# Batched graph layers with several neighbour aggregations over adjacency matrices

A Trainium2 kernel in raw Bass, and a series of changes to it. Each change is traced through the code, then its result is given.

The kernel handles 64 graphs of 128 nodes in NG = 8 turns of G = 8 graphs each. Every engine has its own order string of named steps; `pipeline` walks it trip by trip, and a step marked `@lag` works in trip `number` on turn `number + lag`, so several turns are in flight at once. Steps are ordered across engines only by semaphores: `given(t)` is the count that a producer has reached after turn t, and `before(...)` holds a rewrite until a reader of an earlier turn is done. Work done once, such as degrees, logarithms and tables, is placed in the orders as `pre` steps of turn 0, and most chains inside one engine go through `own`, which signals and waits on `chain_dve` or `chain_pool`. After the fast turns a flag read by `nc.values_load` decides whether the general orders run under `nc.If`.

## The inputs

The reference program's inputs, by name, type and shape:

~~~text
x: float32 [64, 128, 64]
adj: float32 [64, 128, 128]
nodemask: bool [64, 128]
L0_gnn_W_pre: float32 [128, 64]
L0_gnn_b_pre: float32 [64]
L0_gnn_W_post: float32 [832, 64]
L0_gnn_b_post: float32 [64]
L1_gnn_weight: float32 [64, 64]
L1_gnn_bias: float32 [64]
L2_gnn_W1: float32 [64, 128]
L2_gnn_b1: float32 [128]
L2_gnn_W2: float32 [128, 64]
L2_gnn_b2: float32 [64]
~~~

## The kernel

This version passes the check below. Parts that the changes do not touch are left out, as marked.

~~~python
from contextlib import ExitStack
import numpy as np
import concourse.bass as bass
from concourse import mybir
ALU = mybir.AluOpType
ACT = mybir.ActivationFunctionType
AX = mybir.AxisListType
F32 = mybir.dt.float32
BF16 = mybir.dt.bfloat16
I32 = mybir.dt.int32
U8 = mybir.dt.uint8
B, N, D, H = 64, 128, 64, 128
G = 8
NG = B // G
PAIRS = G // 2
C = G * D
LN_EPS = 1e-5
PNA_EPS = 1e-5
AVG_D_LOG = 4.86
DILATE_ABOVE = 10.0
TAUS = (0.25, 0.5, 0.75)
QUANTILE_WEIGHTS = (0.25, 0.5, 0.25)
NEG_BIG = 1.0e9
EMPTY = 2.0 ** 30
HUGE = 3.0e38
ROUND = 8388608.0
FLT_MAX = 3.4028234e38
MEMBER = 128.0
# ... lines 29 to 37 left out
RANKS = int(np.ceil(max(TAUS) * (K2 - 1))) + 1
INV, RATIO, AMP, ATT, RDEN, MASK, RDEN1 = range(7)
NF = 7
ROWW = 3 * NF + 1
KEEP = 3
ROWKEEP = 4
NETWORK = (
# ... lines 45 to 76 left out
    def __init__(self, n):
        self.n = n
        self.fast = n < NG
        self.g = n % NG
        self.blocks = range(1 if self.fast else 4)
    def dil(self, b=None):
        if self.fast:
            return self.n + 1
        return NG + 4 * (self.n - NG) + (3 if b is None else b) + 1
TENSOR_ORDER = """
    g0:3@-1 g0:4@-1 g0:5@-1 g0:6@-1 g0:7@-1 p2@-1 wr:0@-2 cr@-1 mt@-1 kc@0 yl:0@-1 kb@0 yl:1@-1 yr@0 wr:1@-2
    xt@0 b1@-1 wr:2@-2 b2@-1 wr:3@-2 ap@0 wr:4@-2 pre:0@0 wr:5@-2 qp@0 wr:6@-2 b3@-1 wr:7@-2 wr:8@-2 sm@0 ss@0
    g2:0@-1 c2@-2 g2:1@-1 c3@-2 g2:2@-1 p1@0 g2:3@-1 c6@-2 dt@0 va@0 g0:0@0 g0:1@0 g0:2@0"""
SCALAR_ORDER = """
    k2@-1 sd@-1 sg@-1 mts@-1 rank@0 n0q@-1 ysb@0 n0r@-1 b1e@-1 n1q@-1 xs@0 n1r@-1 adj@0 pre:0@0 xh@-1 qo@0 kn@0
    b3e@-1 e2:0@-1 c2e@-2 e2:1@-1 ac@0 n2q@-2 e2:2@-1 n2r@-2 k1@0 e2:3@-1 dtc@0 e0:0@0 e0:1@0 e0:2@0 n3q@-2
    pre:1@0 e0:3@0 e0:4@0 e0:5@0 n3r@-2 e0:6@0 e0:7@0 vt@0"""
VECTOR_ORDER = """
    kcn@0 so:38-43@-2 ys:0@-1 so:43-47@-2 zf:0@-1 so:47-58@-2 P@0 ys:1@-1 so:58-62@-2 zf:1@-1 so:62-65@-2 n0d@-1
    h2:0-1@-1 n0x@-1 so:65-68@-2 wg:0-1@-2 nb@0 wg:1-2@-2 h2:1-2@-1 wg:2-3@-2 z1@-1 h2:2-3@-1 pre:0@0 wg:3-4@-2
    n1d@-1 pre:1@0 wg:4-5@-2 n1x@-1 h2:3-4@-1 wg:5-6@-2 pre:2@0 wg:6-7@-2 h2:4-8@-1 wg:7-9@-2 h2:8-11@-1 ag@-2
    ng@0 rw@0 pre:3@0 em@0 mp@0 z2@-2 cm@1 n2d@-2 n2x@-2 me@0 dr@0 pre:4@0 h0:0-13@0 va2@0 so:0-10@-1 z3@-2
    so:10-15@-1 pre:5@0 so:15-20@-1 n3d@-2 so:20-33@-1 tr@0 n3x@-2 so:33-38@-1"""
GPSIMD_ORDER = """
    we@0 yy:0@0 yy:1@0 pre:1@1 pre:2@1 pb@1 sc@-2 pre:3@-1 p2p@0 p0@1 rp@1 sk@1 pre:0@2 ov@-2 se@1 xr@-1"""
SYNC_ORDER = """
    lr@-1 lc@-1 lx@-1"""
def adj_kernel(nc, x_nat, adj_rows, adj_cols, node_mask, wpack, wrows, out):
    with ExitStack() as ctx:
        def sb(name, shape, dt=F32):
            return ctx.enter_context(nc.sbuf_tensor(name, shape, dt))
        def sem(name):
            return ctx.enter_context(nc.semaphore(name))
        PG = [ctx.enter_context(nc.psum_tensor(f"ring{k}", [128, 512], F32)) for k in range(2)]
        PT = ctx.enter_context(nc.psum_tensor("relab", [128, 1024], F32))
        PQ = ctx.enter_context(nc.psum_tensor("pna", [128, 1024], F32))
        PZ = ctx.enter_context(nc.psum_tensor("rest", [128, 1024], F32))
# ... lines 114 to 165 left out
        R = sb("R", [128, G, N])
# ... lines 167 to 173 left out
        P = sb("P", [128, G, N])
# ... lines 175 to 202 left out
        QQ = sb("QQ", [128, G, 2, D])
# ... lines 204 to 242 left out
        bias_in = sem("bias_in")
        deg_in = [sem(f"deg_in{k}") for k in range(4)]
        made = sem("made")
        logs_in, logs, rows_in, rows_ok = (sem(n) for n in ("logs_in", "logs", "rows_in", "rows_ok"))
        wdve, vps, wok = sem("wdve"), sem("vps"), sem("wok")
        over_a, over_b, over_c = (sem(f"over_{k}") for k in "abc")
        r_in, c_in, xn_in, stored = sem("r_in"), sem("c_in"), sem("xn_in"), sem("stored")
        names = """cm kc_ps kcN gt kb_ps rank P Pb y_ps ysb nbY ap_ps adjP maskP sm_ps keyN dcol rowP skips
            p1_ps key1 selfT drop dt_ps dts va_ps validT p2_ps key2 cr_ps sgnT ovs
            xT_ps xTs qp_ps qh qs pS parts0p parts0 rp s_ps acs asq mean we vv std mT_ps mTs emp hot0 g0_ps slot0 mx
            yl_ps ys yy zf sq0 rd0 sd0 x1 ax_ps AxT z1_ps z1 sq1 rd1 sd1 x2 xT2_ps xT2 xh parts2
            hot2 g2_ps slot2 w_ps weighed o2T hT_ps hT y2_ps z2 sq2 rd2 sd2 x3 z3_ps xr z3 sq3 rd3 sd3 xo
            pick row_ps below below_ps gen_ps gmax gagg agT_ps cntN chain_dve chain_pool chain_act""".split()
        s = {n: sem(n) for n in names}
        def given(t, per=1, k=None):
            return t.n * per + (per if k is None else k)
        def before(eng, name, t, back=1, per=1, k=None):
            if t.fast and t.n >= back:
                eng.wait_ge(s[name], (t.n - back) * per + (per if k is None else k))
        def flat(ap):
            return ap.rearrange("p g d -> p (g d)")
        def bank(ps, k):
            return ps[:, k * 512:(k + 1) * 512]
        def parse(order):
# ... lines 267 to 272 left out
        def pipeline(order, part):
            todo = parse(order)
            low, high = min(x[2] for x in todo), max(x[2] for x in todo)
            for number in range(-high, NG - low):
                for name, which, lag in todo:
                    if 0 <= number + lag < NG:
                        part[name](Turn(number + lag), *which)
        ring, fills = {}, []
        def count_fill(kind, per, ended):
            def note(t, k):
                for j in range(2 if kind != "w" else 1):
                    at = 2 * k + j if kind != "w" else k
                    ring[kind, t.n, at] = (len(fills) % 2, fills[-2] if len(fills) > 1 else None)
                    fills.append((ended, t.n * per + at + 1))
# ... lines 287 to 290 left out
        def sync_steps(sp):
            def lr(t):
                before(sp, "y_ps", t)
                sp.dma_start(R[:, :, :], adj_rows[:, t.g * G:(t.g + 1) * G, :]).then_inc(r_in, 16)
            def lc(t):
                before(sp, "ap_ps", t)
                before(sp, "nbY", t)
                sp.dma_start(Cc[:, :, :], adj_cols[:, t.g * G:(t.g + 1) * G, :]).then_inc(c_in, 16)
            def lx(t):
                before(sp, "xT_ps", t)
                sp.dma_start(xn[:, :, :], x_nat[:, t.g * G:(t.g + 1) * G, :]).then_inc(xn_in, 16)
            return dict(lr=lr, lc=lc, lx=lx)
        CHUNK = 16
# ... lines 304 to 306 left out
        FIRST, OTHERS = slice(0, CHUNK), slice(CHUNK, B)
# ... lines 308 to 319 left out
            def later(load):
                return lambda t: load(t) if t.n else None
            pipeline(SYNC_ORDER, {n: later(f) for n, f in part.items()})
            sp.wait_ge(stored, 16 * B)
        def tensor_steps(pe):
            mm = nc.tensor.matmul
            def add(*a, **k):
                return mm(*a, start=False, stop=True, skip_group_check=True, **k)
            def new(*a, **k):
                return mm(*a, start=True, stop=True, skip_group_check=True, **k)
            def cols(ps, g, n=N):
                return ps[:, g * n:(g + 1) * n]
# ... lines 332 to 345 left out
            def yr(t):
                pe.wait_ge(s["P"], given(t))
                pe.wait_ge(r_in, 16 * given(t))
                for g in range(G):
                    last = new(cols(PT, g), R[:, g, :], P[:, g, :])
                last.then_inc(s["y_ps"], 1)
            def ap(t):
                pe.wait_ge(s["ysb"], given(t))
                for g in range(G):
                    last = new(cols(PT, g), P[:, g, :], Ysb[:, g, :])
                last.then_inc(s["ap_ps"], 1)
# ... lines 357 to 375 left out
            def places(of, signal):
                for h in range(2):
                    last = new(bank(PT, h), umx[:, 1:129], flat(of[:, 4 * h:4 * h + 4, :]))
                last.then_inc(s[signal], 1)
            def p1(t):
                pe.wait_ge(s["maskP"], given(t))
                pe.wait_ge(s["dcol"], t.dil(0))
                pe.wait_ge(s["rowP"], given(t))
                places(maskP, "p1_ps")
# ... lines 385 to 400 left out
            def p2(t):
                pe.wait_ge(s["validT"], given(t))
                pe.wait_ge(made, 4)
                places(validT, "p2_ps")
# ... lines 405 to 428 left out
            def ss(t):
                pe.wait_ge(s["qs"], given(t))
                pe.wait_ge(s["pS"], given(t))
                for g in range(G):
                    last = new(cols(PQ, g), adjP[t.n % KEEP][:, g, :], QQ[:, g, :, :].rearrange("p k d -> p (k d)"))
                last.then_inc(s["s_ps"], 1)
            def mt(t):
                pe.wait_ge(s["acs"], given(t))
                pe.wait_ge(s["mean"], given(t))
                pe.wait_ge(s["std"], given(t))
                for g in range(G):
                    last = nc.tensor.transpose(cols(PQ, g), m4[:, g, :, :].rearrange("p k d -> p (k d)"), ident[:, :])
                last.then_inc(s["mT_ps"], 1)
            def g0(t, g):
                if g == 0:
                    pe.wait_ge(s["parts0"], given(t))
                    pe.wait_ge(s["emp"], given(t))
                    pe.wait_ge(wok, 2)
                for j, (lo, hi, slots_in) in enumerate(((0, SPLIT0, 4), (SPLIT0, W0, K0))):
                    which, last = ring["g0", t.n, 2 * g + j]
                    if last:
                        pe.wait_ge(s[last[0]], last[1])
                    new(PG[which][:, 0:hi - lo], rowsel[:, g, :], emp[:, lo:hi])
                    pe.wait_ge(s["hot0"], given(t, K0, slots_in))
                    for part in range(3):
                        done = add(PG[which][:, 0:hi - lo], parts0[:, g, part, :, :].rearrange("p k d -> p (k d)"),
                                   hot[:, g, lo:hi])
                    done.then_inc(s["g0_ps"], 1)
            def yl(t, h):
                pe.wait_ge(s["mTs"], given(t))
                pe.wait_ge(s["mx"], given(t))
                if h:
                    pe.wait_ge(s["zf"], given(t, 2, h))
                for c in (2 * h, 2 * h + 1):
                    both = bank(PQ, c % 2).rearrange("p (a w) -> p a w", a=2)[:, :, 0:3 * D]
                    new(both, rows3[:, :], biasb[:, 1, 0:6 * D].rearrange("p (a w) -> p a w", a=2))
                    add(both, xT[:, c, :], bdx[:, :, :])
                    for a in range(2):
                        add(both[:, a, :], mT[:, 2 * c + a, :, :].rearrange("p k d -> p (k d)"), flat(raw[:, 3:6, :]))
                        last = add(both[:, a, :], mxT[:, 2 * c + a, :], wmm[:, :])
                last.then_inc(s["yl_ps"], 1)
            def b1(t):
                pe.wait_ge(s["x1"], given(t))
                pe.wait_ge(s["adjP"], given(t))
                pe.wait_ge(wok, 1)
                before(pe, "z3", t, 2)
                for g in range(G):
                    a, c = g % 2, g // 2
                    last = new(PZ[64 * a:64 * a + 64, c * N:(c + 1) * N], x1[:, g, :], adjP[t.n % KEEP][:, g, :])
                last.then_inc(s["ax_ps"], 1)
            def b2(t):
                pe.wait_ge(s["AxT"], given(t))
                new(bank(PZ, 1), rows3[:, :], biasb[:, 2, :])
                for c in range(PAIRS):
                    last = add(PZ[:, 512 + c * N:512 + (c + 1) * N], AxT[:, c, :], bdw[:, :, :])
                last.then_inc(s["z1_ps"], 1)
            def b3(t):
                pe.wait_ge(s["x2"], given(t))
                for c in range(PAIRS):
                    last = nc.tensor.transpose(cols(PZ, c), flat(x2[t.n % 2][:, 2 * c:2 * c + 2, :]), ident[:, :])
                last.then_inc(s["xT2_ps"], 1)
            def g2(t, c):
                if c == 0:
                    pe.wait_ge(s["parts2"], given(t))
                for j, (lo, hi, slots_in) in enumerate(((0, SPLIT2, 3), (SPLIT2, W2, K2))):
                    which, last = ring["g2", t.n, 2 * c + j]
# ... lines 495 to 505 left out
                    done.then_inc(s["g2_ps"], 1)
            def wr(t, r):
                pe.wait_ge(s["sgnT"], given(t))
                pe.wait_ge(wok, 3)
                which, last = ring["w", t.n, r]
                if last:
# ... lines 512 to 528 left out
            def c6(t):
                pe.wait_ge(s["x3"], given(t))
                for g in range(G):
                    last = new(PZ[:, 512 + g * D:512 + (g + 1) * D], adjP[t.n % KEEP][:, g, :], x3[:, g, :])
                last.then_inc(s["z3_ps"], 1)
# ... lines 534 to 571 left out
            def pre(t, k):
                if t.n == 0:
                    pe.wait_ge(wdve, 1)
                    nc.tensor.matmul(PZ[:, 0:3 * D], wat, flat(raw[:, 6:9, :]), start=True, stop=True).then_inc(vps, 1)
# ... lines 576 to 579 left out
        def scalar_steps(act):
            A = nc.scalar.activation
# ... lines 582 to 590 left out
            def ysb(t):
                act.wait_ge(s["y_ps"], given(t))
                act.wait_ge(s["cm"], given(t))
                A(flat(Ysb[:, :, :]), PT[:, :], ACT.Copy).then_inc(s["ysb"], 1)
            def adj(t):
                act.wait_ge(s["ap_ps"], given(t))
                before(act, "z3_ps", t, KEEP)
                A(flat(adjP[t.n % KEEP][:, :, :]), PT[:, :], ACT.Copy).then_inc(s["adjP"], 1)
# ... lines 599 to 606 left out
            def k1(t):
                act.wait_ge(s["p1_ps"], given(t))
                before(act, "hot0", t, 1, K0)
                A(flat(key1[:, :, :]), PT[:, :], ACT.Relu, bias=not_member[:, 0:1]).then_inc(s["key1"], 1)
            def dtc(t, b=0):
                act.wait_ge(s["dt_ps"], t.dil(b))
                if not b:
                    before(act, "va_ps", t)
                A(flat(dts[:, b, :, :]), PT[:, 0:256], ACT.Copy, scale=-1.0).then_inc(s["dts"], 1)
            def vt(t):
                act.wait_ge(s["va_ps"], given(t))
                before(act, "cr_ps", t)
                A(flat(validT[:, :, :]), PT[:, :], ACT.Relu).then_inc(s["validT"], 1)
            def k2(t):
                act.wait_ge(s["p2_ps"], given(t))
                before(act, "hot2", t, 2, K2)
                A(flat(key2[t.n % 2][:, :, :]), PT[:, :], ACT.Relu, bias=not_member[:, 0:1]).then_inc(s["key2"], 1)
            def sg(t):
# ... lines 625 to 629 left out
                A(flat(sgnT[t.n % KEEP][:, :, :]), PT[0:32, 0:512], ACT.Sign,
                  bias=step_at[:, 0:1]).then_inc(s["sgnT"], 1)
            def xs(t):
                act.wait_ge(s["xT_ps"], given(t))
                before(act, "yl_ps", t, 1, 2)
                A(flat(xT[:, :, :]), PQ[:, 0:512], ACT.Copy).then_inc(s["xTs"], 1)
            def qo(t):
                both = PQ[:, :].rearrange("p (c k w) -> p c k w", c=PAIRS, k=2)
                def paired(ap):
                    return ap.rearrange("p (c a) d -> p c a d", c=PAIRS)
                def split(ap):
                    return ap.rearrange("p c (a d) -> p c a d", a=2)
                q, p = split(both[:, :, 0, :]), split(both[:, :, 1, :])
                act.wait_ge(s["qp_ps"], given(t))
                before(act, "yl_ps", t, 1, 2)
                before(act, "g0_ps", t, 1, 2 * G)
                before(act, "we", t)
                A(paired(QQ[:, :, 0, :]), q, ACT.Copy)
                A(paired(parts0[:, :, 0, 0, :]), q, ACT.Copy).then_inc(s["qh"], 1)
                A(paired(QQ[:, :, 1, :]), q, ACT.Square).then_inc(s["qs"], 1)
                A(paired(pS[:, :, :]), p, ACT.Copy).then_inc(s["pS"], 1)
            def ac(t):
                act.wait_ge(s["s_ps"], given(t))
                act.wait_ge(s["rowP"], given(t))
                act.wait_ge(s["parts0p"], given(t))
                for g in range(G):
                    last = A(QQ[:, g, :, :].rearrange("p k d -> p (k d)"), PQ[:, g * N:(g + 1) * N], ACT.Copy,
                             scale=rowP[t.n % ROWKEEP][:, g, INV:INV + 1])
                last.then_inc(s["acs"], 1)
                act.wait_ge(s["acs"], given(t))
                before(act, "rd1", t)
                A(sqF[:, :, :], QQ[:, :, 0, :], ACT.Square).then_inc(s["asq"], 1)
            def sd(t):
                act.wait_ge(s["vv"], given(t))
                before(act, "mT_ps", t)
                A(m4[:, :, 1, :], wv[:, :, :], ACT.Sqrt, bias=eps[:, 0:1]).then_inc(s["std"], 1)
            def mts(t):
                act.wait_ge(s["mT_ps"], given(t))
                act.wait_ge(s["we"], given(t))
                A(mT[:, :, :, :].rearrange("p g k d -> p (g k d)"), PQ[:, :], ACT.Copy).then_inc(s["mTs"], 1)
            def e0(t, g):
                if g == 0:
                    act.wait_ge(logs_in, 2)
                    before(act, "yl_ps", t, 1, 2)
                for j, (lo, hi) in enumerate(((0, SPLIT0), (SPLIT0, W0))):
                    act.wait_ge(s["g0_ps"], given(t, 2 * G, 2 * g + j + 1))
                    A(slot0[:, g, lo:hi], PG[ring["g0", t.n, 2 * g + j][0]][:, 0:hi - lo],
                      ACT.Copy).then_inc(s["slot0"], 1)
            def e2(t, c):
                if c == 0:
                    act.wait_ge(logs_in, 2)
                    before(act, "o2T", t)
                for j, (lo, hi) in enumerate(((0, SPLIT2), (SPLIT2, W2))):
                    act.wait_ge(s["g2_ps"], given(t, 2 * PAIRS, 2 * c + j + 1))
                    A(slot2[:, c, lo:hi], PG[ring["g2", t.n, 2 * c + j][0]][:, 0:hi - lo],
                      ACT.Copy).then_inc(s["slot2"], 1)
            def square(t, sq, z, ready, signal):
                act.wait_ge(s[ready[0]], ready[1])
                A(sq[:, :, :], z[:, :, :], ACT.Square).then_inc(s[signal], 1)
            def root(t, st, summed, signal):
                act.wait_ge(s[summed], given(t))
                A(st[:, 1, :], st[:, 0, :], ACT.Sqrt, bias=eps[:, 1:2], scale=1.0 / D).then_inc(s[signal], 1)
            def n0q(t):
                act.wait_ge(s["vv"], given(t))
                square(t, sqF, zF, ("zf", given(t, 2)), "sq0")
            def n0r(t):
                root(t, stF, "rd0", "sd0")
            def n1q(t):
                square(t, sqF, zF, ("z1", given(t)), "sq1")
            def n1r(t):
                root(t, stF, "rd1", "sd1")
            def n2q(t):
                before(act, "rd3", t)
                square(t, sqB, zB, ("z2", given(t)), "sq2")
            def n2r(t):
                root(t, stB, "rd2", "sd2")
            def n3q(t):
                square(t, sqB, zB, ("z3", given(t)), "sq3")
            def n3r(t):
                root(t, stB, "rd3", "sd3")
            def b1e(t):
                act.wait_ge(s["ax_ps"], given(t))
                before(act, "z1_ps", t)
                A(flat(AxT[:, :, :]), PZ[:, 0:512], ACT.Copy).then_inc(s["AxT"], 1)
            def b3e(t):
                act.wait_ge(s["xT2_ps"], given(t))
                before(act, "hT_ps", t, 2)
                A(flat(x2T[t.n % 2][:, :, :]), PZ[:, 0:512], ACT.Copy).then_inc(s["xT2"], 1)
            def xh(t):
                act.wait_ge(s["x2"], given(t))
                before(act, "g2_ps", t, 1, 2 * PAIRS)
                A(parts2[:, :, 0, :], x2[t.n % 2][:, :, :], ACT.Copy).then_inc(s["xh"], 1)
            def c2e(t):
                act.wait_ge(s["hT_ps"], given(t))
                before(act, "y2_ps", t)
                A(hT[:, :, :, :].rearrange("p a c n -> p (a c n)"), PZ[:, :], ACT.Relu,
                  bias=b1t).then_inc(s["hT"], 1)
# ... lines 727 to 731 left out
            def logarithm(graphs, number):
                act.wait_ge(logs_in, number)
                nc.scalar.activation(rtmp[:, 1, graphs], rtmp[:, 0, graphs], ACT.Ln).then_inc(logs, 1)
            def pre(t, k):
                if t.n == 0:
                    logarithm((FIRST, OTHERS)[k], k + 1)
            act.wait_ge(made, 3)
            pipeline(SCALAR_ORDER, dict(part, pre=pre))
        def gpsimd_steps(pool):
            V = nc.gpsimd
            count = [0]
            def own(ins):
                count[0] += 1
                ins.then_inc(s["chain_pool"], 1)
                pool.wait_ge(s["chain_pool"], count[0])
# ... lines 747 to 801 left out
                own(V.tensor_tensor(low, src, at[0], ALU.subtract))
                own(V.tensor_copy(at[1], low))
                own(V.tensor_tensor(low, low, at[1], ALU.subtract))
                own(V.tensor_copy(at[2], low))
                pool.sem_inc(rows_ok, 1)
            def parts(whole, dst):
                own(V.tensor_tensor(rest[:, :, :], whole, dst(0), ALU.subtract))
                own(V.tensor_copy(dst(1), rest[:, :, :]))
                own(V.tensor_tensor(rest[:, :, :], rest[:, :, :], dst(1), ALU.subtract))
                own(V.tensor_copy(dst(2), rest[:, :, :]))
            def factor(t, which):
                return rowP[t.n % ROWKEEP][:, :, which:which + 1].broadcast_to([128, G, D])
            def pb(t):
                pool.wait_ge(s["P"], given(t))
                before(pool, "va_ps", t)
                V.tensor_copy(flat(Pb[:, :, :]), flat(P[:, :, :])).then_inc(s["Pb"], 1)
            def se(t):
                pool.wait_ge(s["p1_ps"], given(t))
                V.affine_select(out=selfT[:, :, :], in_=maskP[:, :, :], compare_op=ALU.not_equal, fill=1.0, base=0,
                                pattern=[[0, G], [-1, N]], channel_multiplier=1).then_inc(s["selfT"], 1)
            def sk(t, b=0):
                pool.wait_ge(s["dcol"], t.dil(b))
                if t.dil(b) > 1:
# ... lines 825 to 829 left out
                own(V.tensor_scalar(skp[:, 0, :], skp[:, 1, :], -ROUND, None, ALU.add))
                own(V.tensor_tensor(skp[:, 2, :], skp[:, 2, :], on, ALU.mult))
                own(V.tensor_tensor(skp[:, 3, :], skp[:, 0, :], skp[:, 2, :], ALU.mult))
                own(V.tensor_tensor(skp[:, 4, :], skp[:, 3, :], skp[:, 2, :], ALU.add))
                own(V.tensor_scalar(skp[:, 4, :], skp[:, 4, :], -1.0, None, ALU.add))
                V.tensor_tensor(skp[:, 5, :], skp[:, 4, :], skp[:, 3, :], ALU.add).then_inc(s["skips"], 1)
            def p0(t):
                pool.wait_ge(s["qh"], given(t))
                before(pool, "g0_ps", t, 1, 2 * G)
                parts(QQ[:, :, 0, :], lambda k: parts0[:, :, k, 0, :])
                pool.sem_inc(s["parts0p"], 1)
            def rpd(t):
                pool.wait_ge(s["pS"], given(t))
                pool.wait_ge(s["rowP"], given(t))
                before(pool, "mean", t)
                ins = V.tensor_tensor(rp[:, :, :], pS[:, :, :], factor(t, RATIO), ALU.mult)
                ins.then_inc(s["rp"], 1)
                pool.wait_ge(s["rp"], given(t))
                own(V.tensor_tensor(pS[:, :, :], pS[:, :, :], rp[:, :, :], ALU.subtract))
            def we(t):
                pool.wait_ge(s["mean"], given(t))
                before(pool, "std", t)
                own(V.tensor_tensor(wv[:, :, :], m4[:, :, 0, :], QQ[:, :, 0, :], ALU.add))
                own(V.tensor_tensor(wv[:, :, :], wv[:, :, :], pS[:, :, :], ALU.mult))
                V.tensor_tensor(wv[:, :, :], wv[:, :, :], QQ[:, :, 1, :], ALU.add).then_inc(s["we"], 1)
            def yy_(t, h):
                pool.wait_ge(s["ys"], given(t, 2, h + 1))
                if t.n or h:
                    pool.wait_ge(s["zf"], given(t, 2, h))
                V.tensor_tensor(yy[:, :, :], ys[:, :, 0, :], ys[:, :, 1, :], ALU.add).then_inc(s["yy"], 1)
            def p2p(t):
                pool.wait_ge(s["xh"], given(t))
                before(pool, "g2_ps", t, 1, 2 * PAIRS)
                parts(x2[t.n % 2][:, :, :], lambda k: parts2[:, :, k, :])
                pool.sem_inc(s["parts2"], 1)
            def ov(t):
                pool.wait_ge(s["sgnT"], given(t))
                if t.n:
                    pool.wait_ge(s["ovs"], t.n)
                V.tensor_tensor(flat(ovs[:, :, :]), flat(ovs[:, :, :]), flat(sgnT[t.n % KEEP][:, :, :]),
                                ALU.add).then_inc(s["ovs"], 1)
            def xr_(t):
                pool.wait_ge(s["x3"], given(t))
                before(pool, "z3", t)
                V.tensor_tensor(xr[:, :, :], x3[:, :, :], factor(t, RDEN1), ALU.mult).then_inc(s["xr"], 1)
            def sc(t):
                pool.wait_ge(s["xo"], given(t))
                pool.wait_ge(s["rowP"], given(t))
                for g in range(G):
                    nc.gpsimd.indirect_dma_start(
                        out=out, out_offset=bass.IndirectOffsetOnAxis(ap=idx[t.n % ROWKEEP][:, g:g + 1], axis=0),
                        in_=xo[:, g, :], in_offset=None).then_inc(stored, 16)
            once = (constants, lambda: split_rows(FIRST, 1), tables, lambda: split_rows(OTHERS, 2))
            def pre(t, k):
                if t.n == 0:
                    once[k]()
            return dict(pre=pre, pb=pb, se=se, sk=sk, p0=p0, rp=rpd,
                        we=we, yy=yy_, p2p=p2p, ov=ov, xr=xr_, sc=sc)
        def gpsimd_fast(pool):
            part = gpsimd_steps(pool)
            pipeline(GPSIMD_ORDER, part)
        def vector_steps(dve):
            V = nc.vector
            count = [0]
            marks = {}
            def mark(what, ins):
                count[0] += 1
                ins.then_inc(s["chain_dve"], 1)
                marks[what] = count[0]
            def need(what):
                if what in marks:
                    dve.wait_ge(s["chain_dve"], marks[what])
            def own(ins):
                mark("own", ins)
                need("own")
            def per_row(ap, n=D):
                return ap.unsqueeze(2).broadcast_to([128, ap.shape[1], n])
            def factor(t, which, n=G):
                return rowP[t.n % ROWKEEP][:, :, which:which + 1].broadcast_to([128, n, D])
            def degrees(graphs):
                for k in range(graphs.start // CHUNK, graphs.stop // CHUNK):
                    dve.wait_ge(deg_in[k], 16)
                    own(V.tensor_reduce(deg[:, k * CHUNK:(k + 1) * CHUNK], chunk[k], AX.X, ALU.add))
                V.tensor_scalar(rtmp[:, 0, graphs], deg[:, graphs], 1.0, None, ALU.add).then_inc(logs_in, 1)
            def factors(graphs, number):
                dve.wait_ge(logs_in, number)
                own(V.reciprocal(rows[:, RDEN, graphs], rtmp[:, 0, graphs]))
                own(V.tensor_scalar(rows[:, RDEN, graphs], rows[:, RDEN, graphs], FLT_MAX, None, ALU.min))
# ... lines 918 to 971 left out
            def tables():
# ... lines 973 to 986 left out
                V.tensor_scalar(step_at[:, :], step, -1.0, 0.5, ALU.mult, ALU.add)
                V.tensor_scalar(parity[:, 0:2], rank_no[0:32, 0:2], odd, None, ALU.is_equal)
                V.tensor_scalar(steps_of[:, 1:2], step, -2.0, 0.0, ALU.add, ALU.max)
                V.memset(steps_of[:, 2:3], 0.5)
                V.tensor_scalar(steps_of[:, 3:4], step, 1.5, -0.5, ALU.is_gt, ALU.mult)
                V.tensor_scalar(cap0[:, :], slot, 0.0, 128.0, ALU.mult, ALU.add)
                V.tensor_scalar(cap2[:, :], step, 0.0, 2.0 * 128 - 126, ALU.mult, ALU.add)
                V.tensor_scalar(steps_of[:, 0:1], step, 0.5, float(K2), ALU.is_lt, ALU.mult)
                own(V.tensor_scalar(row_is[0:32, 1:2], step, K2 + 0.5, None, ALU.is_lt))
                own(V.tensor_tensor(parity[:, :], parity[:, :], row_is[0:32, 1:2].broadcast_to([32, 2]), ALU.mult))
                V.scalar_tensor_tensor(out=steps_of[:, 0:1], in0=step, scalar=-1.0, in1=steps_of[:, 0:1],
                                       op0=ALU.add, op1=ALU.add)
                for k in range(1, K0 + 1):
                    less = CAP0[k - 1] - (CAP0[k] if k < K0 else 0)
                    if less:
                        own(V.tensor_scalar(row_is[:, 1:2], slot, k - 0.5, -float(less), ALU.is_gt, ALU.mult))
                        own(V.tensor_tensor(cap0[:, :], cap0[:, :], row_is[:, 1:2], ALU.add))
                for k in range(1, K2 + 1):
                    less = CAP2[k - 1] - (CAP2[k] if k < K2 else 0)
# ... lines 1006 to 1037 left out
            def cm_(t):
                dve.wait_ge(c_in, 16 * given(t))
                before(dve, "kb_ps", t)
                V.tensor_scalar(flat(Cm[:, :, :]), flat(Cc[:, :, :]), 0.0, None, ALU.is_gt).then_inc(s["cm"], 1)
# ... lines 1042 to 1065 left out
            def mp(t):
                dve.wait_ge(s["adjP"], given(t))
                before(dve, "va_ps", t)
                V.tensor_scalar(flat(maskP[:, :, :]), flat(adjP[t.n % KEEP][:, :, :]), 0.0, None,
                                ALU.is_gt).then_inc(s["maskP"], 1)
# ... lines 1071 to 1081 left out
            def dr(t, b=0):
# ... lines 1083 to 1093 left out
                last.then_inc(s["drop"], 1)
            def em(t):
                dve.wait_ge(s["rowP"], given(t))
                before(dve, "g0_ps", t, 1, 2 * G)
                V.tensor_scalar(emp[:, :], pcol[:, :], nkS[:, t.g:t.g + 1], -EMPTY, ALU.is_gt,
                                ALU.mult).then_inc(s["emp"], 1)
            def h0(t, lo, hi):
                dve.wait_ge(s["key1"], given(t))
                before(dve, "g2_ps", t, 1, 2 * PAIRS)
                for k in range(lo, hi):
                    V.tensor_scalar(hot[:, :, OFF0[k]:OFF0[k] + CAP0[k]], key1[:, :, 0:CAP0[k]], k + 1.0, None,
                                    ALU.is_equal).then_inc(s["hot0"], 1)
            def h2(t, lo, hi):
                dve.wait_ge(s["key2"], given(t))
                dve.wait_ge(s["g0_ps"], given(t, 2 * G))
                for k in range(lo, hi):
                    V.tensor_scalar(hot[:, :, OFF2[k]:OFF2[k] + CAP2[k]], key2[t.n % 2][:, :, 0:CAP2[k]], k + 1.0, None,
                                    ALU.is_equal).then_inc(s["hot2"], 1)
            def ng(t):
                dve.wait_ge(s["qh"], given(t))
                dve.wait_ge(s["parts0p"], given(t))
                V.tensor_scalar(parts0[:, :, :, 1, :].rearrange("p g k d -> p (g k) d"),
                                parts0[:, :, :, 0, :].rearrange("p g k d -> p (g k) d"), -1.0, None,
                                ALU.mult).then_inc(s["parts0"], 1)
            def me(t):
                dve.wait_ge(s["acs"], given(t))
                dve.wait_ge(s["rp"], given(t))
                before(dve, "mT_ps", t)
                V.tensor_tensor(m4[:, :, 0, :], rp[:, :, :], QQ[:, :, 0, :], ALU.add).then_inc(s["mean"], 1)
            def va2(t):
                dve.wait_ge(s["we"], given(t))
                dve.wait_ge(s["asq"], given(t))
                own(V.tensor_tensor(wv[:, :, :], wv[:, :, :], sqF[:, :, :], ALU.max))
                V.tensor_tensor(wv[:, :, :], wv[:, :, :], sqF[:, :, :], ALU.subtract).then_inc(s["vv"], 1)
            def tr(t):
                dve.wait_ge(s["slot0"], given(t, 2 * G))
                def at(k, n, c=None):
                    return slot0[:, :, OFF0[k]:OFF0[k] + (c or n)]
                def fold(dst, src):
                    return V.tensor_tensor(dst, dst, src, ALU.max)
                mark("narrow", fold(slot0[:, :, OFF0[8]:OFF0[10]], slot0[:, :, OFF0[10]:OFF0[12]]))
# ... lines 1135 to 1143 left out
                need("narrow")
                fold(at(0, 96), at(4, 96)).then_inc(s["mx"], 1)
            def y4():
                return PQ[:, :].rearrange("p (g w) -> p g w", g=4)
            def ys_(t, h):
                dve.wait_ge(s["yl_ps"], given(t, 2, h + 1))
                if t.n or h:
                    dve.wait_ge(s["yy"], given(t, 2, h))
                V.tensor_tensor(ys[:, :, :, :], y4()[:, :, D:3 * D].rearrange("p g (f d) -> p g f d", f=2),
                                rowP[t.n % ROWKEEP][:, 4 * h:4 * h + 4, AMP:ATT + 1].unsqueeze(3).broadcast_to(
                                    [128, 4, 2, D]), ALU.mult).then_inc(s["ys"], 1)
            def zf_(t, h):
                dve.wait_ge(s["yy"], given(t, 2, h + 1))
                if h == 0:
                    before(dve, "x2", t)
                V.tensor_tensor(zF[:, 4 * h:4 * h + 4, :], y4()[:, :, 0:D], yy[:, :, :],
                                ALU.add).then_inc(s["zf"], 1)
            def summed(t, st, sq, squared, signal):
                dve.wait_ge(s[squared], given(t))
                V.tensor_reduce(st[:, 0, :], sq[:, :, :], AX.X, ALU.add).then_inc(s[signal], 1)
            def norm(t, dst, z, st, rooted, signal):
                dve.wait_ge(s[rooted], given(t))
                own(V.reciprocal(st[:, 2, :], st[:, 1, :]))
                V.tensor_tensor(dst, z[:, :, :], per_row(st[:, 2, :]), ALU.mult).then_inc(s[signal], 1)
            def n0d(t):
                summed(t, stF, sqF, "sq0", "rd0")
            def n0x(t):
                before(dve, "ax_ps", t)
                norm(t, x1[:, :, :], zF, stF, "sd0", "x1")
            def z1_(t):
                dve.wait_ge(s["z1_ps"], given(t))
                dve.wait_ge(s["x1"], given(t))
                V.tensor_tensor(flat(zF[:, :, :]), PZ[:, 512:1024], flat(x1[:, :, :]), ALU.add).then_inc(s["z1"], 1)
            def n1d(t):
                summed(t, stF, sqF, "sq1", "rd1")
            def n1x(t):
                norm(t, x2[t.n % 2][:, :, :], zF, stF, "sd1", "x2")
            def wire(w, side, c):
                if side:
                    return swap[:, :, OFF2[w] - 128:OFF2[w] - 128 + c]
                return slot2[:, :, OFF2[w]:OFF2[w] + c]
# ... lines 1185 to 1204 left out
                def fold(a, b):
                    c = min(CAP2[a], CAP2[b])
                    return V.tensor_tensor(wire(a, ends[a], c), wire(a, ends[a], c), wire(b, ends[b], c), ALU.add)
# ... lines 1208 to 1225 left out
            def n2d(t):
                summed(t, stB, sqB, "sq2", "rd2")
            def n2x(t):
                before(dve, "z3_ps", t)
                before(dve, "xr", t)
                norm(t, x3[:, :, :], zB, stB, "sd2", "x3")
# ... lines 1232 to 1237 left out
            def n3d(t):
                summed(t, stB, sqB, "sq3", "rd3")
            def n3x(t):
                if t.n:
                    dve.wait_ge(stored, 16 * G * t.n)
                norm(t, xo[:, :, :], zB, stB, "sd3", "xo")
            def restart():
                dve.wait_ge(s["chain_dve"], count[0])
                dve.sem_clear(s["chain_dve"])
                count[0] = 0
                marks.clear()
            def flip_fills():
                own(V.tensor_scalar(row0e[:, :], row0e[:, :], -1.0, None, ALU.mult))
                own(V.tensor_scalar(nege[:, :], nege[:, :], -1.0, None, ALU.mult))
# ... lines 1252 to 1319 left out
                V.tensor_tensor(excess[:, 3:4], excess[:, 0:1], excess[:, 1:2], ALU.max).then_inc(over_a, 1)
                dve.wait_ge(over_b, 1)
                own(V.tensor_reduce(over[0:1, :], PZ[0:1, 0:128], AX.X, ALU.max))
                V.tensor_copy(overi[0:1, :], over[0:1, :]).then_inc(over_c, 1)
            once = (prepare, weigh_in, tables, rank_weights, lambda: degrees(OTHERS), lambda: factors(OTHERS, 2))
            def pre(t, k):
                if t.n == 0:
                    once[k]()
            return dict(pre=pre, flip_fills=flip_fills, cm=cm_, kcn=kcn, P=P_, nb=nb, mp=mp, rw=rw, dr=dr, em=em, h0=h0, h2=h2,
                        ng=ng, me=me, va2=va2, tr=tr, ys=ys_, zf=zf_, n0d=n0d, n0x=n0x, z1=z1_, n1d=n1d, n1x=n1x, so=so,
                        wg=wg, ag=ag, z2=z2_, n2d=n2d, n2x=n2x, z3=z3_, n3d=n3d, n3x=n3x, general0=general0,
                        general2=general2, check_counts=check_counts)
        def vector_fast(dve):
            part = vector_steps(dve)
            pipeline(VECTOR_ORDER, part)
            part["check_counts"]()
        with nc.Block() as block:
            block.sync(sync_fast)
            block.tensor(tensor_fast)
            block.scalar(scalar_fast)
            block.gpsimd(gpsimd_fast)
            block.vector(vector_fast)
        GENERAL = {
            "tensor": """kc kb yr ap sm:0 p1 dt:0 sm:1 dt:1 sm:2 dt:2 sm:3 dt:3 va p2 cr xt qp ss mt general0 yl:0 yl:1
                b1 b2 b3 general2 c2 c3 c6""",
            "scalar": """rank ysb adj kn:0 k1 dtc:0 kn:1 dtc:1 kn:2 dtc:2 kn:3 dtc:3 vt k2 sg xs qo ac sd mts n0q n0r
                b1e n1q n1r b3e xh c2e n2q n2r n3q n3r""",
            "gpsimd": "pb sk:0 se sk:1 sk:2 sk:3 p0 rp we yy:0 yy:1 p2p xr sc",
            "vector": """cm kcn P nb:0 mp rw dr:0 nb:1 dr:1 nb:2 dr:2 nb:3 dr:3 ng me va2 general0 ys:0 zf:0 ys:1 zf:1
                n0d n0x z1 n1d n1x general2 z2 n2d n2x z3 n3d n3x""",
        }
        def general(part, order, t):
            for step in order.split():
                name, _, which = step.partition(":")
                part[name](t, *([int(which)] if which else []))
        any_over = nc.values_load(overi[0:1, 0:1], min_val=0, max_val=1)
        with nc.If(any_over > 0):
            for n in range(NG, 2 * NG):
# ... lines 1358 to 1360 left out
                    def _(sp):
                        part = sync_steps(sp)
                        for name in ("lc", "lr", "lx"):
                            part[name](t)
                        sp.wait_ge(stored, 16 * G * (n + 1))
                    @block.tensor
                    def _(pe):
                        general(tensor_steps(pe), GENERAL["tensor"], t)
                    @block.scalar
                    def _(act):
                        general(scalar_steps(act), GENERAL["scalar"], t)
                    @block.gpsimd
                    def _(pool):
                        pool.sem_clear(s["chain_pool"])
                        general(gpsimd_steps(pool), GENERAL["gpsimd"], t)
# ... lines 1376 to 1382 left out
def kernel(**inputs):
# ... lines 1384 to 1414 left out
    for name, v in laid.items():
        v = np.ascontiguousarray(v)
        arrays[f"{name}_dram"] = v
        args.append(nc.dram_tensor(f"{name}_dram", v.shape, mybir.dt.from_np(v.dtype), kind="ExternalInput").ap())
    args.append(nc.dram_tensor("out_dram", (B * N, D), F32, kind="ExternalOutput").ap())
# ... lines 1420 to 1423 left out
~~~

## The check

Each version is built for the chip and then run in the instruction-level simulator with its race detector on. The run must end, and the outputs must be finite and agree with the reference within bounds. A version can fail by a data race (a PSUM bank conflict among them), a semaphore race, a deadlock, NaN or inf, wrong values, a read of memory that it has not written, or a refusal by the build. The simulator fills memory that was never written with NaN and refuses most reads of bytes that still belong to an earlier tile.

## Change 1, to the kernel above

This one passes the check and is taken as given; later changes start from it.

~~~diff
--- before.py
+++ after.py
@@ -83,24 +83,27 @@
         if self.fast:
             return self.n + 1
         return NG + 4 * (self.n - NG) + (3 if b is None else b) + 1
-TENSOR_ORDER = """
-    g0:3@-1 g0:4@-1 g0:5@-1 g0:6@-1 g0:7@-1 p2@-1 wr:0@-2 cr@-1 mt@-1 kc@0 yl:0@-1 kb@0 yl:1@-1 yr@0 wr:1@-2
-    xt@0 b1@-1 wr:2@-2 b2@-1 wr:3@-2 ap@0 wr:4@-2 pre:0@0 wr:5@-2 qp@0 wr:6@-2 b3@-1 wr:7@-2 wr:8@-2 sm@0 ss@0
-    g2:0@-1 c2@-2 g2:1@-1 c3@-2 g2:2@-1 p1@0 g2:3@-1 c6@-2 dt@0 va@0 g0:0@0 g0:1@0 g0:2@0"""
-SCALAR_ORDER = """
-    k2@-1 sd@-1 sg@-1 mts@-1 rank@0 n0q@-1 ysb@0 n0r@-1 b1e@-1 n1q@-1 xs@0 n1r@-1 adj@0 pre:0@0 xh@-1 qo@0 kn@0
-    b3e@-1 e2:0@-1 c2e@-2 e2:1@-1 ac@0 n2q@-2 e2:2@-1 n2r@-2 k1@0 e2:3@-1 dtc@0 e0:0@0 e0:1@0 e0:2@0 n3q@-2
-    pre:1@0 e0:3@0 e0:4@0 e0:5@0 n3r@-2 e0:6@0 e0:7@0 vt@0"""
-VECTOR_ORDER = """
-    kcn@0 so:38-43@-2 ys:0@-1 so:43-47@-2 zf:0@-1 so:47-58@-2 P@0 ys:1@-1 so:58-62@-2 zf:1@-1 so:62-65@-2 n0d@-1
-    h2:0-1@-1 n0x@-1 so:65-68@-2 wg:0-1@-2 nb@0 wg:1-2@-2 h2:1-2@-1 wg:2-3@-2 z1@-1 h2:2-3@-1 pre:0@0 wg:3-4@-2
-    n1d@-1 pre:1@0 wg:4-5@-2 n1x@-1 h2:3-4@-1 wg:5-6@-2 pre:2@0 wg:6-7@-2 h2:4-8@-1 wg:7-9@-2 h2:8-11@-1 ag@-2
-    ng@0 rw@0 pre:3@0 em@0 mp@0 z2@-2 cm@1 n2d@-2 n2x@-2 me@0 dr@0 pre:4@0 h0:0-13@0 va2@0 so:0-10@-1 z3@-2
-    so:10-15@-1 pre:5@0 so:15-20@-1 n3d@-2 so:20-33@-1 tr@0 n3x@-2 so:33-38@-1"""
-GPSIMD_ORDER = """
-    we@0 yy:0@0 yy:1@0 pre:1@1 pre:2@1 pb@1 sc@-2 pre:3@-1 p2p@0 p0@1 rp@1 sk@1 pre:0@2 ov@-2 se@1 xr@-1"""
-SYNC_ORDER = """
-    lr@-1 lc@-1 lx@-1"""
+ORDER = """
+    cm@1 kc@1 kcn@1 kb@1 rank@1 P@1 pb@1 yr@1 ysb@1 nb@1 ap@1 adj@1 mp@1 sm@1 kn@1 rw@1 sk@1 p1@1 k1@1 se@1 dr@1 dt@1
+    dtc@1 va@1 vt@1 p2@1 k2@1 cr@1 sg@1 ov@1
+    em@0 h0:0-13@0 ss@0 ac@0 me@0 we@0 va2@0 sd@0 mt@0 mts@0
+    g0:0@0 e0:0@0 g0:1@0 e0:1@0 g0:2@0 e0:2@0 g0:3@0 e0:3@0 g0:4@0 e0:4@0 g0:5@0 e0:5@0 g0:6@0 e0:6@0 g0:7@0 e0:7@0
+    tr@0 yl:0@0 ys:0@0 yy:0@0 zf:0@0 yl:1@0 ys:1@0 yy:1@0 zf:1@0
+    xt@1 xs@1 qp@1 qo@1 p0@1 ng@1 rp@1 n0q@0 n0d@0 n0r@0 n0x@0
+    b1@0 b1e@0 b2@0 z1@0 n1q@0 n1d@0 n1r@0 n1x@0 b3@0 b3e@0 xh@0 p2p@0 h2:0-11@0
+    so:0-99@-1 wr:0@-1 wr:1@-1 wg:0-1@-1 wr:2@-1 wg:1-2@-1 wr:3@-1 wg:2-3@-1 wr:4@-1 wg:3-4@-1 wr:5@-1 wg:4-5@-1
+    wr:6@-1 wg:5-6@-1 wr:7@-1 wg:6-7@-1 wr:8@-1 wg:7-9@-1 ag@-1
+    g2:0@0 e2:0@0 g2:1@0 e2:1@0 g2:2@0 e2:2@0 g2:3@0 e2:3@0
+    c2@-1 c2e@-1 c3@-1 z2@-1 n2q@-1 n2d@-1 n2r@-1 n2x@-1 xr@-1 c6@-1 z3@-1 n3q@-1 n3d@-1 n3r@-1 n3x@-1 sc@-1
+    lc@2 lr@2 lx@1
+"""
+def only(names):
+    return " ".join(x for x in ORDER.split() if x.partition("@")[0].partition(":")[0] in names.split())
+TENSOR_ORDER = "pre:0@1 " + only("kc kb yr ap sm p1 dt va p2 cr xt qp ss mt g0 yl b1 b2 b3 g2 wr c2 c3 c6")
+SCALAR_ORDER = "pre:0@1 pre:1@0 " + only("rank ysb adj kn k1 dtc vt k2 sg xs qo ac sd mts e0 e2 n0q n0r n1q n1r n2q n2r n3q n3r b1e b3e xh c2e")
+VECTOR_ORDER = "pre:0@1 pre:1@1 pre:2@1 pre:3@1 pre:4@0 pre:5@0 " + only("cm kcn P nb mp rw dr em h0 ng me va2 tr ys zf n0d n0x z1 n1d n1x h2 so wg ag z2 n2d n2x z3 n3d n3x")
+GPSIMD_ORDER = "pre:0@1 pre:1@1 pre:2@1 pre:3@0 " + only("pb se sk p0 rp we yy p2p ov xr sc")
+SYNC_ORDER = only("lc lr lx")
 def adj_kernel(nc, x_nat, adj_rows, adj_cols, node_mask, wpack, wrows, out):
     with ExitStack() as ctx:
         def sb(name, shape, dt=F32):
@@ -470,7 +473,6 @@
             def b1(t):
                 pe.wait_ge(s["x1"], given(t))
                 pe.wait_ge(s["adjP"], given(t))
-                pe.wait_ge(wok, 1)
                 before(pe, "z3", t, 2)
                 for g in range(G):
                     a, c = g % 2, g // 2
@@ -669,7 +671,6 @@
                 A(mT[:, :, :, :].rearrange("p g k d -> p (g k d)"), PQ[:, :], ACT.Copy).then_inc(s["mTs"], 1)
             def e0(t, g):
                 if g == 0:
-                    act.wait_ge(logs_in, 2)
                     before(act, "yl_ps", t, 1, 2)
                 for j, (lo, hi) in enumerate(((0, SPLIT0), (SPLIT0, W0))):
                     act.wait_ge(s["g0_ps"], given(t, 2 * G, 2 * g + j + 1))
@@ -808,7 +809,7 @@
                 own(V.tensor_tensor(rest[:, :, :], whole, dst(0), ALU.subtract))
                 own(V.tensor_copy(dst(1), rest[:, :, :]))
                 own(V.tensor_tensor(rest[:, :, :], rest[:, :, :], dst(1), ALU.subtract))
-                own(V.tensor_copy(dst(2), rest[:, :, :]))
+                return V.tensor_copy(dst(2), rest[:, :, :])
             def factor(t, which):
                 return rowP[t.n % ROWKEEP][:, :, which:which + 1].broadcast_to([128, G, D])
             def pb(t):
@@ -836,8 +837,7 @@
             def p0(t):
                 pool.wait_ge(s["qh"], given(t))
                 before(pool, "g0_ps", t, 1, 2 * G)
-                parts(QQ[:, :, 0, :], lambda k: parts0[:, :, k, 0, :])
-                pool.sem_inc(s["parts0p"], 1)
+                parts(QQ[:, :, 0, :], lambda k: parts0[:, :, k, 0, :]).then_inc(s["parts0p"], 1)
             def rpd(t):
                 pool.wait_ge(s["pS"], given(t))
                 pool.wait_ge(s["rowP"], given(t))
@@ -860,8 +860,7 @@
             def p2p(t):
                 pool.wait_ge(s["xh"], given(t))
                 before(pool, "g2_ps", t, 1, 2 * PAIRS)
-                parts(x2[t.n % 2][:, :, :], lambda k: parts2[:, :, k, :])
-                pool.sem_inc(s["parts2"], 1)
+                parts(x2[t.n % 2][:, :, :], lambda k: parts2[:, :, k, :]).then_inc(s["parts2"], 1)
             def ov(t):
                 pool.wait_ge(s["sgnT"], given(t))
                 if t.n:
~~~

## Change 2, on top of change 1

~~~diff
--- before.py
+++ after.py
@@ -473,6 +473,7 @@
             def b1(t):
                 pe.wait_ge(s["x1"], given(t))
                 pe.wait_ge(s["adjP"], given(t))
+                pe.wait_ge(wok, 1)
                 before(pe, "z3", t, 2)
                 for g in range(G):
                     a, c = g % 2, g // 2
@@ -678,7 +679,6 @@
                       ACT.Copy).then_inc(s["slot0"], 1)
             def e2(t, c):
                 if c == 0:
-                    act.wait_ge(logs_in, 2)
                     before(act, "o2T", t)
                 for j, (lo, hi) in enumerate(((0, SPLIT2), (SPLIT2, W2))):
                     act.wait_ge(s["g2_ps"], given(t, 2 * PAIRS, 2 * c + j + 1))
@@ -809,7 +809,7 @@
                 own(V.tensor_tensor(rest[:, :, :], whole, dst(0), ALU.subtract))
                 own(V.tensor_copy(dst(1), rest[:, :, :]))
                 own(V.tensor_tensor(rest[:, :, :], rest[:, :, :], dst(1), ALU.subtract))
-                return V.tensor_copy(dst(2), rest[:, :, :])
+                own(V.tensor_copy(dst(2), rest[:, :, :]))
             def factor(t, which):
                 return rowP[t.n % ROWKEEP][:, :, which:which + 1].broadcast_to([128, G, D])
             def pb(t):
@@ -837,7 +837,8 @@
             def p0(t):
                 pool.wait_ge(s["qh"], given(t))
                 before(pool, "g0_ps", t, 1, 2 * G)
-                parts(QQ[:, :, 0, :], lambda k: parts0[:, :, k, 0, :]).then_inc(s["parts0p"], 1)
+                parts(QQ[:, :, 0, :], lambda k: parts0[:, :, k, 0, :])
+                pool.sem_inc(s["parts0p"], 1)
             def rpd(t):
                 pool.wait_ge(s["pS"], given(t))
                 pool.wait_ge(s["rowP"], given(t))
@@ -860,7 +861,8 @@
             def p2p(t):
                 pool.wait_ge(s["xh"], given(t))
                 before(pool, "g2_ps", t, 1, 2 * PAIRS)
-                parts(x2[t.n % 2][:, :, :], lambda k: parts2[:, :, k, :]).then_inc(s["parts2"], 1)
+                parts(x2[t.n % 2][:, :, :], lambda k: parts2[:, :, k, :])
+                pool.sem_inc(s["parts2"], 1)
             def ov(t):
                 pool.wait_ge(s["sgnT"], given(t))
                 if t.n:
~~~

The change restores the `wok` wait in `b1`, the `own` around the last copy in `parts` and the separate `pool.sem_inc` for `parts0p` and `parts2`, and drops the `logs_in` wait from `e2`. Two things are to be checked: whether Scalar's first write of `slot2` still follows what `logs_in` guarded, and whether the last copy in `parts` has completed when each `pool.sem_inc` runs.

SCALAR_ORDER in the version it starts from opens with `pre:0@1 pre:1@0`. In trip 0 `pre:1` calls `logarithm` with `number` 2, so `act.wait_ge(logs_in, number)` waits for 2. `e2:0@0`, which makes Scalar's first write of `slot2`, comes later in that trip on the same queue. `degrees` raises the count on an instruction issued after every reduction over `chunk` has been waited for by `own`, so those reads are over when `slot2` is written.

`own` attaches `ins.then_inc(s["chain_pool"], 1)` to the copy, adds one to `count[0]` and issues `pool.wait_ge(s["chain_pool"], count[0])`. As many increments exist as instructions were passed to `own`, so the count is reached only when all of them have completed, the last copy included. `pool.sem_inc(s["parts0p"], 1)` and `pool.sem_inc(s["parts2"], 1)` stand behind that wait. Each rises once a turn, as the `given(t)` waits in `ng`, `ac` and `g2` require. The `wok` wait in `b1` asks for 1, and `g0` has asked for 2 earlier in trip 0.

Verdict: it passes the check.

Result: the version passed the check.

## Change 3, on top of change 1

~~~diff
--- before.py
+++ after.py
@@ -678,7 +678,6 @@
                       ACT.Copy).then_inc(s["slot0"], 1)
             def e2(t, c):
                 if c == 0:
-                    act.wait_ge(logs_in, 2)
                     before(act, "o2T", t)
                 for j, (lo, hi) in enumerate(((0, SPLIT2), (SPLIT2, W2))):
                     act.wait_ge(s["g2_ps"], given(t, 2 * PAIRS, 2 * c + j + 1))
@@ -837,7 +836,8 @@
             def p0(t):
                 pool.wait_ge(s["qh"], given(t))
                 before(pool, "g0_ps", t, 1, 2 * G)
-                parts(QQ[:, :, 0, :], lambda k: parts0[:, :, k, 0, :]).then_inc(s["parts0p"], 1)
+                parts(QQ[:, :, 0, :], lambda k: parts0[:, :, k, 0, :])
+                pool.sem_inc(s["parts0p"], 1)
             def rpd(t):
                 pool.wait_ge(s["pS"], given(t))
                 pool.wait_ge(s["rowP"], given(t))
~~~

The change drops the `logs_in` wait from `e2` and makes `p0` raise `parts0p` by a separate `pool.sem_inc` after `parts`, instead of from the copy that `parts` returns. Two things are to be checked: whether Scalar's first write of `slot2` still follows what `logs_in` guarded, and whether the last copy into `parts0` has completed when `parts0p` rises.

Scalar's order begins with `pre:0@1 pre:1@0`, and `pre:1` waits for `logs_in` at 2 through `logarithm`. `e2:0@0` lies behind it in trip 0 on the same queue, so Scalar's first write of `slot2` keeps its place without the dropped line.

`parts` puts its first three instructions through `own` and ends with `return V.tensor_copy(dst(2), rest[:, :, :])`, which has neither an increment nor a wait. `p0` now discards that instruction and runs `pool.sem_inc(s["parts0p"], 1)`. The Trainium skill's page "PSUM — Partial Sum Buffer" states that an increment executed by the sequencer can fire while the engine instruction ahead of it is in flight.

In turn 0, then, `parts0p` becomes 1 while the copy into `parts0[:, :, 2, 0, :]` is under way. `ng` passes `dve.wait_ge(s["qh"], given(t))` and `dve.wait_ge(s["parts0p"], given(t))` and reads `parts0[:, :, :, 0, :]`, all three parts. Part 0 came from `qo` and part 1 was waited for; part 2 has no earlier turn that filled it. Vector reads memory that was never written.

Verdict: it reads memory that it has not written, or goes out of bounds.

Result: the version read memory that it had not written, or went out of bounds.

~~~text
RuntimeError: Attempt to read data for sbuf tensor parts0 (id: 91) accessed memory that's partially uninitialized
~~~

## Change 4, on top of change 1

~~~diff
--- before.py
+++ after.py
@@ -678,7 +678,6 @@
                       ACT.Copy).then_inc(s["slot0"], 1)
             def e2(t, c):
                 if c == 0:
-                    act.wait_ge(logs_in, 2)
                     before(act, "o2T", t)
                 for j, (lo, hi) in enumerate(((0, SPLIT2), (SPLIT2, W2))):
                     act.wait_ge(s["g2_ps"], given(t, 2 * PAIRS, 2 * c + j + 1))
@@ -860,7 +859,8 @@
             def p2p(t):
                 pool.wait_ge(s["xh"], given(t))
                 before(pool, "g2_ps", t, 1, 2 * PAIRS)
-                parts(x2[t.n % 2][:, :, :], lambda k: parts2[:, :, k, :]).then_inc(s["parts2"], 1)
+                parts(x2[t.n % 2][:, :, :], lambda k: parts2[:, :, k, :])
+                pool.sem_inc(s["parts2"], 1)
             def ov(t):
                 pool.wait_ge(s["sgnT"], given(t))
                 if t.n:
~~~

The change makes `p2p` raise `parts2` by a separate `pool.sem_inc` after `parts`, instead of from the copy that `parts` returns, and drops the `logs_in` wait from `e2`. Two things are to be checked: whether the last copy into the buffer `parts2` has completed when the semaphore `parts2` rises, and whether Scalar's first write of `slot2` still follows what `logs_in` guarded.

`parts` issues four instructions: the subtraction, the copy into `dst(1)`, the second subtraction, all three through `own`, and then `return V.tensor_copy(dst(2), rest[:, :, :])` without one. For `p2p` the last copy writes `parts2[:, :, 2, :]`. The returned instruction is now dropped, so nothing is attached to it, and `pool.sem_inc(s["parts2"], 1)` follows. GpSimd's sequencer executes that increment itself; the wait ahead of it on `chain_pool` counts up to the second subtraction and stops one instruction short of the copy.

The Tensor engine opens `g2` of a turn on `pe.wait_ge(s["parts2"], given(t))`. From turn 0 on this count can be reached with the copy still in flight, so the matmul on the third part reads `parts2` ordered behind the second subtraction only. Write and read of the same bytes are left unordered, which is a data race whatever the timing of one run.

The `slot2` side holds: `pre:1@0` at the head of Scalar's trip 0 waits for `logs_in` at 2, ahead of `e2:0@0`.

Verdict: it fails with a data race.

Result: the version failed with a data race.

~~~text
RaceCondition: Single-core race (core 0)
READ(parts2) without proper synchronization with prior op WRITE(parts2) which is Pool instruction #99, but this READ is only synchronized with Pool instructions through #98.
Prior Instruction I-5012 :  PL TensorCopy wait:S[chain_pool]>=58 out=[dt.bfloat16@parts2_set+128:[[1536, 128], [192, 8], [1, 64]]] in=[dt.float32@rest__set:[[512, 128], [1, 512]]] 
Current Instruction I-537 :  PE Matmult out=[dt.float32@ring0_set:[[512, 64], [1, 384]]] in=[dt.bfloat16@hot_set:[[6720, 128], [1, 384]], dt.bfloat16@parts2_set+128:[[1536, 128], [1, 64]]] start_tensor_calc=False stop_tensor_calc=True tile_size=(128, 64) tile_position=(0, 0) 
~~~

## Change 5, on top of change 1

~~~diff
--- before.py
+++ after.py
@@ -678,7 +678,6 @@
                       ACT.Copy).then_inc(s["slot0"], 1)
             def e2(t, c):
                 if c == 0:
-                    act.wait_ge(logs_in, 2)
                     before(act, "o2T", t)
                 for j, (lo, hi) in enumerate(((0, SPLIT2), (SPLIT2, W2))):
                     act.wait_ge(s["g2_ps"], given(t, 2 * PAIRS, 2 * c + j + 1))
@@ -992,7 +991,7 @@
                 V.tensor_scalar(cap2[:, :], step, 0.0, 2.0 * 128 - 126, ALU.mult, ALU.add)
                 V.tensor_scalar(steps_of[:, 0:1], step, 0.5, float(K2), ALU.is_lt, ALU.mult)
                 own(V.tensor_scalar(row_is[0:32, 1:2], step, K2 + 0.5, None, ALU.is_lt))
-                own(V.tensor_tensor(parity[:, :], parity[:, :], row_is[0:32, 1:2].broadcast_to([32, 2]), ALU.mult))
+                V.tensor_tensor(parity[:, :], parity[:, :], row_is[0:32, 1:2].broadcast_to([32, 2]), ALU.mult)
                 V.scalar_tensor_tensor(out=steps_of[:, 0:1], in0=step, scalar=-1.0, in1=steps_of[:, 0:1],
                                        op0=ALU.add, op1=ALU.add)
                 for k in range(1, K0 + 1):
~~~

The change drops the `logs_in` wait from `e2` and, in `tables`, issues the product into `parity` without `own`, so without its increment of and wait on `chain_dve`. Two things are to be checked: whether that product has read `row_is` before the following loop rewrites it and has landed before `parity` is used, and whether Scalar's first write of `slot2` still follows what `logs_in` guarded.

`own` issues its instruction first and waits for `chain_dve` afterwards. The comparison into `row_is[0:32, 1:2]` still has one, so it has landed before the product into `parity` reads it. The product now has no increment and no wait, and the `scalar_tensor_tensor` into `steps_of` after it has none either. The loop over `range(1, K0 + 1)` emits nothing where `less` is 0; where it is not, as at `k` equal to `K0` with `less` equal to `CAP0[K0 - 1]`, it starts with `own(V.tensor_scalar(row_is[:, 1:2], slot, k - 0.5, -float(less), ALU.is_gt, ALU.mult))`.

At the first such `k` this instruction overwrites rows 0 to 31 of the column that the product reads. The last wait before it covers the comparison, one instruction short of the product. Queue position supplies no wait. The rewrite of `row_is` races with the product's read, ahead of any use of `parity`.

`slot2` is in order: Scalar's `pre:1@0` waits for `logs_in` at 2 before `e2:0@0`.

Verdict: it fails with a data race.

Result: the version failed with a data race.

~~~text
RaceCondition: Single-core race (core 0)
WRITE(row_is) without proper synchronization with prior op READ(row_is) which is DVE instruction #83, but this WRITE is only synchronized with DVE instructions through #82.
Prior Instruction I-5787 : DVE TensorTensor wait:S[chain_dve]>=29 out=[dt.float32@parity_set:[[2, 32], [1, 2]]] in=[dt.float32@parity_set:[[2, 32], [1, 2]], dt.float32@row_is_set+1:[[4, 32], [0, 2]]] op=AluOpType.mult 
Current Instruction I-5789 : DVE TensorScalarPtr out=[dt.float32@row_is_set+1:[[4, 112], [1, 1]]] in=[dt.float32@row_is_set:[[4, 112], [1, 1]], 3.5, -32] op0=AluOpType.is_gt reverse0=False op1=AluOpType.mult reverse1=False apply_transpose=False is_tensor_scalar_addr=False is_scalar_tensor_tensor=False is_tensor_tensor_scan=False negate_second_output=False  update:S[chain_dve]++1
~~~
